# Transformer decoder layer: latent self-attention, cross-attention, top-two expert feed-forward

A Trainium2 kernel in raw Bass, and a series of changes to it. Each change is traced through the code, then its result is given.

Five engines each run one instruction stream over B = 2 rows of NT = 8 token tiles, and counting semaphores order them; most thresholds on the families `s`, `v`, `rt`, `w` and `e` start from `CREDIT`. A first pass normalizes X, projects it to queries, keys and values, splits the queries into six bf16 parts in QX, transposes these through PSUM and copies them into QT. Causal attention then walks a build-time list `order`, shared by the Tensor, Scalar and Vector engines, in which score maxima, their transposes, exponentials, value products and projections of neighbouring items interleave across the eight PSUM banks. A second pass makes queries in the same way for cross-attention on the context. Finally tokens are routed to two experts each, scattered into sorted order through DRAM, run through the experts and combined into the output.

## The inputs

The reference program's inputs, by name, type and shape:

~~~text
x: float32 [2, 1024, 256]
ctx_1024: float32 [2, 77, 256]
L0_attn_Wc_down: float32 [256, 128]
L0_attn_Wq_up: float32 [128, 256]
L0_attn_Wkv_up: float32 [128, 32]
L0_attn_Wc_proj: float32 [256, 256]
L0_xattn_W_qkv: float32 [256, 768]
L0_xattn_b_qkv: float32 [768]
L0_xattn_W_out: float32 [256, 256]
L0_xattn_b_out: float32 [256]
L0_ffn_gate_w: float32 [14, 256]
L0_ffn_w1: float32 [14, 256, 512]
L0_ffn_b1: float32 [14, 512]
L0_ffn_w2: float32 [14, 512, 256]
L0_ffn_b2: float32 [14, 256]
~~~

## The kernel

This version passes the check below. Parts that the changes do not touch are left out, as marked.

~~~python
from contextlib import ExitStack
import concourse.bass as bass
from concourse import mybir
ALU = mybir.AluOpType
ACT = mybir.ActivationFunctionType
BF16 = mybir.dt.bfloat16
F16 = mybir.dt.float16
U32 = mybir.dt.uint32
I32 = mybir.dt.int32
F32 = mybir.dt.float32
AX_X = mybir.AxisListType.X
P = 128
EPS = 1e-5
CREDIT = 1
BIG = -1.0e30
UP = 64.0
SPLIT = 6
def decoder_layer(nc, x, ctx_in, w_down, w_qup, w_kvup, w_proj, w_qkv, b_qkv, w_out, b_out,
                  gate_w, w1, b1, w2, b2, out):
    B, T, D = x.shape
    S = ctx_in.shape[1]
    E, _, F = w1.shape
    HD = w_kvup.shape[1] // 2
    H = D // HD
    LAT = w_down.shape[1]
    C = D // P
    FC = F // P
    NT = T // P
    N = B * NT
    KQ = SPLIT * HD
    KM = KQ + 3
    HV = HD + 1
    HG = 4
    G = H // HG
    SCALE = float(HD) ** -0.5
    SP = 80
    NX = (2 * T * B + E * (P - 1)) // P
    NX += (NX + 1) % 2
    LEVELS = T * B // P
    WPE = C * F
    assert LAT == P and WPE == FC * D and KQ <= 96 and HG * P == 512 and S <= SP
    EARLY = 8
    ZERO = [(k, min(k + 2 * WPE // D, NX)) for k in range(0, NX, 2 * WPE // D)]
    with ExitStack() as stack:
        def sb(name, shape, dt=F32):
            return stack.enter_context(nc.sbuf_tensor(name, shape, dt))
        def sem(name):
            return stack.enter_context(nc.semaphore(name))
        ps = stack.enter_context(nc.psum_tensor("ps", [P, 8, 512], F32))
        def bank(k):
            return ps[:, k, :]
        X = sb("X", [P, N, D])
        WORDS = E * 2 * WPE
        BIGBUF = sb("BIGBUF", [P, WORDS])
# ... lines 55 to 70 left out
        QT = place([N, H, P], BF16)
        QF = place([NT, D + 2 * HD])
        QX = place([2, H, SPLIT, HD], BF16)
        qrest = place([H, HD])
        KX = place([NT, KQ + 16], BF16)
        KX2 = place([B, H, KQ + 16], BF16)[0:S]
        KV2 = place([B, 2 * D])[0:S]
        KT = place([B, T], BF16)
        LT = place([T])
# ... lines 80 to 84 left out
        XN = sb("XN", [P, NT, D])
        XT = sb("XT", [P, C, T])
        ARENA = sb("ARENA", [P, E * D])
        PR = ARENA[:, 0:3 * 2 * 512].rearrange("p (a u t) -> p a u t", a=3, u=2)
        YN = ARENA[:, 3 * 2 * 512:3 * 2 * 512 + 2 * D].rearrange("p (a d) -> p a d", a=2)
        b2all = ARENA[:].rearrange("p (e d) -> p e d", e=E)
        STG = [sb("STG", [P, 2 * WPE])[:], XN[:].rearrange("p n d -> p (n d)")]
        XN3 = sb("XN3", [P, N, D])
        taken[0] = 0
        CX = place([B, D], src=XN3)[0:S]
        CT = place([B, C, S], src=XN3)
# ... lines 96 to 99 left out
        VX = place([N, 32], src=XN3)
# ... lines 101 to 118 left out
        KTBUF = sb("KTBUF", [P, 1, B * H * SP // 2])
# ... lines 120 to 124 left out
        MP = sb("MP", [P, 2, 3, H], BF16)
        MT = sb("MT", [3 * H, 2, P], BF16)
        rinv = sb("rinv", [P, 2, H])
        YF = XT[:, 0, :].rearrange("p (a t) -> p a t", a=2)
        YT = sb("YT", [P, 2, C, P])
# ... lines 130 to 164 left out
        TE = sb("TE", [1, NX], I32)
        teh = sb("teh", [1, NX])
        TE3 = sb("TE3", [1, NX], I32)
        XG = XN[:, 0:2, :]
        X16 = XN[:, 2:4, :].rearrange("p a d -> p (a d)").bitcast(F16).rearrange("p (a h c t) -> p a h c t", a=2, h=2, c=C)
        YS = XN[:, 4:6, :]
        HF = XT[:, 0, :].rearrange("p (a f) -> p a f", a=2)
        H16 = XT[:, 1, :].bitcast(F16).rearrange("p (a h f) -> p a h f", a=2, h=2)
        RET = BIGBUF[:, 0:2 * N * D].rearrange("p (k n d) -> p k n d", k=2, n=N)
        FINAL = BIGBUF[:, 2 * N * D:3 * N * D].rearrange("p (n d) -> p n d", n=N)
        XS = nc.dram_tensor("sorted_in", (NX * P, D), F32, kind="Internal").ap()
        YD = nc.dram_tensor("sorted_out", (NX * P, D), F32, kind="Internal").ap()
# ... lines 177 to 213 left out
        LEAD = 2
        def max_tiles(i):
            keys = (i + 1) * P
            head = min(keys, 512)
            hb = 512 // head
            tiles = [(h, hb, 0, head, 0) for h in range(0, H, hb)]
            if keys > 512:
                hb = 512 // (keys - 512)
                tiles += [(h, hb, 512, keys - 512, 1) for h in range(0, H, hb)]
            return tiles
        def pairs(i):
            units = [(g, j) for j in range(i + 1) for g in range(G)]
            return [units[k:k + 2] for k in range(0, len(units), 2)]
        def schedule():
            order = []
            for n in range(min(LEAD, N)):
                order += [("max", n, k) for k in range(len(max_tiles(items[n][1])))] + [("mt", n, 0)]
            flat = [(n, p) for n in range(N) for p in range(len(pairs(items[n][1])))]
            order += [("st",) + flat[0]]
            for q, (n, p) in enumerate(flat):
                np_ = len(pairs(items[n][1]))
                maxima = []
                if n + LEAD < N:
                    m = [("max", n + LEAD, k) for k in range(len(max_tiles(items[n + LEAD][1])))]
                    maxima = m[len(m) * p // np_:len(m) * (p + 1) // np_]
                if n > 0 and p == 0:
                    order += [("yf", n - 1, 0)]
                order += maxima[:1]
                if q + 1 < len(flat) and flat[q + 1][0] == n:
                    order += [("st",) + flat[q + 1]]
                order += maxima[1:]
                if q + 1 < len(flat) and flat[q + 1][0] != n:
                    order += [("st",) + flat[q + 1]]
                order += [("pv", n, p)]
                if n > 0 and p == 0 and n - 1 + LEAD < N:
                    order += [("mt", n - 1 + LEAD, 0)]
                if n > 0:
                    after = [("ytr", n - 1, 0), ("yt", n - 1, 0), ("proj", n - 1, 0)]
                    if p > 0:
                        order += after[p - 1:p]
                    if p == np_ - 1:
                        order += after[p:]
            return order + [("yf", N - 1, 0), ("ytr", N - 1, 0), ("yt", N - 1, 0), ("proj", N - 1, 0)]
        order = schedule()
        ring = [o for o in order if o[0] in ("max", "mt")]
        ring_at = {o: k for k, o in enumerate(ring)}
        def maxima_to(r):
            return sum(o[0] == "max" for o in ring[:r + 1])
        def chunks(i):
            return 2 if (i + 1) * P > 512 else 1
# ... lines 264 to 269 left out
        def _(sp):
# ... lines 271 to 276 left out
            for n in range(N):
                sp.wait_ge(mt_ready, n + 1)
                b, i = items[n]
                for k in range(3):
                    sp.dma_start(QT[KQ + k:KQ + k + 1, b * NT + i, :, :],
                                 MT[k * H:(k + 1) * H, n % 2, :]).then_inc(mrows[n % 2], 16)
            sp.wait_ge(zeroed, 16 * len(ZERO))
            sp.wait_ge(v["xn_transposed"], CREDIT + N)
            for a in range(2):
# ... lines 286 to 308 left out
            def load(u, c):
                if not isinstance(u, int) or u * 2 + c >= 2:
                    sp.wait_ge(e["xg_transposed"], CREDIT + u * 2 + (c - 1))
                sp.dma_start(XG[:, c % 2, :], XS[bass.ds((u * 2 + c) * P, P)]).then_inc(xg_loaded[c % 2], 16)
            def store(u, c):
                sp.wait_ge(e["y_ready"], CREDIT + u * 2 + (c + 1))
                sp.dma_start(YD[bass.ds((u * 2 + c) * P, P)], YS[:, c % 2, :]).then_inc(ys_stored[c % 2], 16)
# ... lines 316 to 332 left out
        def _(pool):
            chain = [0]
            def link(ins):
                chain[0] += 1
                ins.then_inc(pool_chain, 1)
                pool.wait_ge(pool_chain, chain[0])
            def stepper(b, base, per):
                local = [0]
                def step(ins):
                    local[0] += 1
                    assert local[0] <= per
                    ins.then_inc(pool_chain, 1)
                    pool.wait_ge(pool_chain, b * per + (base + local[0]))
                return step
# ... lines 347 to 375 left out
            with pool.Fori(0, B) as b:
                pool.wait_ge(s["var_ready"], CREDIT + b + 1)
                nc.gpsimd.tensor_tensor(rstd[:, :], ve[:, :], halfneg[:, 0:NT], ALU.pow).then_inc(s["rstd_ready"], 1)
                step = stepper(b, base, NT)
                for i in range(NT):
                    q = QF[:, i, 0:D].rearrange("p (h d) -> p h d", h=H)
                    xq = QX[:, i % 2]
                    pool.wait_ge(s["qf_ready"], CREDIT + b * NT + (i + 1))
                    pool.wait_ge(s["qx_ready"], CREDIT + b * NT + i)
                    pool.wait_ge(s["qh_ready"], CREDIT + b * NT + (i + 1))
                    step(nc.gpsimd.tensor_tensor(qrest[:], q, xq[:, :, 0, :], ALU.subtract))
                    pool.wait_ge(s["qm_ready"], CREDIT + b * NT + (i + 1))
                    nc.gpsimd.tensor_tensor(xq[:, :, 5, :], qrest[:], xq[:, :, 3, :],
                                            ALU.subtract).then_inc(s["qx_ready"], 1)
            chain[0] += B * NT
            def context_parts(b):
                pool.wait_ge(s["kv2_ready"], CREDIT + b + 1)
                k = KV2[:, b, 0:D].rearrange("p (h d) -> p h d", h=H)
                part = [KX2[:, b, :, q * HD:(q + 1) * HD] for q in range(SPLIT)]
                for q in (3, 5):
                    nc.gpsimd.tensor_copy(part[q], k)
                link(nc.gpsimd.tensor_copy(part[0], k))
                link(nc.gpsimd.tensor_tensor(krest2[:], k, part[0], ALU.subtract))
                nc.gpsimd.tensor_copy(part[4], krest2[:])
                link(nc.gpsimd.tensor_copy(part[1], krest2[:]))
                nc.gpsimd.tensor_copy(V2X[:, b, :, 0:HD], KV2[:, b, D:2 * D].rearrange("p (h d) -> p h d", h=H))
                nc.gpsimd.tensor_tensor(part[2], krest2[:], part[1], ALU.subtract).then_inc(s["kx2_ready"], 1)
            for n in range(N):
                if chunks(items[n][1]) == 1:
                    pool.wait_ge(smax_free, maxima_to(ring_at[("max", n, len(max_tiles(items[n][1])) - 1)]))
                else:
                    pool.wait_ge(nm_ready, sum(chunks(i) == 2 for _, i in items[:n + 1]))
                if n >= 2:
                    pool.wait_ge(mt_ready, n - 1)
                m = nm[:, n % 2, :]
                link(nc.gpsimd.tensor_copy(MP[:, n % 2, 0, :], m))
                link(nc.gpsimd.tensor_tensor(mrest[:], m, MP[:, n % 2, 0, :], ALU.subtract))
                link(nc.gpsimd.tensor_copy(MP[:, n % 2, 1, :], mrest[:]))
                nc.gpsimd.tensor_tensor(MP[:, n % 2, 2, :], mrest[:], MP[:, n % 2, 1, :],
                                        ALU.subtract).then_inc(mp_ready, 1)
                if n in (4, 6):
                    context_parts((n - 4) // 2)
            with pool.Fori(0, B) as b:
                step = stepper(b, chain[0], NT)
                pool.wait_ge(v["var_ready"], CREDIT + b + 1)
                nc.gpsimd.tensor_tensor(rstd[:, :], ve[:, :], halfneg[:, 0:NT], ALU.pow).then_inc(v["rstd_ready"], 1)
                for i in range(NT):
                    q = QF[:, i, 0:D].rearrange("p (h d) -> p h d", h=H)
                    xq = QX[:, i % 2]
                    pool.wait_ge(v["qf_ready"], CREDIT + b * NT + (i + 1))
                    pool.wait_ge(v["qx_ready"], CREDIT + b * NT + i)
                    pool.wait_ge(v["qh_ready"], CREDIT + b * NT + (i + 1))
                    step(nc.gpsimd.tensor_tensor(qrest[:], q, xq[:, :, 0, :], ALU.subtract))
                    pool.wait_ge(v["qm_ready"], CREDIT + b * NT + (i + 1))
                    nc.gpsimd.tensor_tensor(xq[:, :, 5, :], qrest[:], xq[:, :, 3, :],
                                            ALU.subtract).then_inc(v["qx_ready"], 1)
            chain[0] += B * NT
            with pool.Fori(0, B) as b:
                step = stepper(b, chain[0], 2 * NT)
                for i in range(NT):
                    pool.wait_ge(v["smax_free"], CREDIT + b * NT + (i + 1))
                    pool.wait_ge(v["mt_ready"], CREDIT + b * NT + max(i - 1, 0))
                    m = nm[:, i % 2, :]
                    pool.wait_ge(v["mp_ready"], CREDIT + b * NT + i)
                    step(nc.gpsimd.tensor_tensor(MP[:, i % 2, 0, :], m, zerosH[:], ALU.add))
                    nc.gpsimd.tensor_tensor(mrest[:], m, MP[:, i % 2, 0, :], ALU.subtract)
                    step(nc.gpsimd.tensor_tensor(MP[:, i % 2, 1, :], m, MP[:, i % 2, 0, :], ALU.subtract))
                    nc.gpsimd.tensor_tensor(MP[:, i % 2, 2, :], mrest[:], MP[:, i % 2, 1, :],
                                            ALU.subtract).then_inc(v["mp_ready"], 1)
            chain[0] += B * 2 * NT
            pool.wait_ge(v["qt_ready"], CREDIT + N)
            for k in range(E - EARLY):
                pool.wait_ge(stg_loaded[k % 2], 32 * (k // 2 + 1))
                nc.gpsimd.tensor_scalar(W16[:, EARLY + k, :, 0, :], STG[k % 2].rearrange("p (m x) -> p m x", m=2), UP, None,
                                        ALU.mult).then_inc(w["hi_ready"], 1)
            for b in range(B):
                row = slice(b * NT, (b + 1) * NT)
                pool.wait_ge(rt["var_ready"], CREDIT + b + 1)
                nc.gpsimd.tensor_tensor(rstd3[:, row], ve3[:, row], halfneg[:, 0:NT], ALU.pow).then_inc(rt["rstd_ready"], 1)
            pool.wait_ge(slot_ready, 1)
            pool.wait_ge(zeroed, 16 * len(ZERO))
            for n in range(N):
                for k in range(2):
                    nc.gpsimd.indirect_dma_start(XS, bass.IndirectOffsetOnAxis(slot[:, k, n:n + 1], 0), XN3[:, n, :],
                                                 None).then_inc(scattered, 16)
            for a in range(2):
                pool.wait_ge(ys_stored[a], CREDIT + 16 * ((NX + 1 - a) // 2))
            for n in range(N):
                for k in range(2):
# ... lines 465 to 468 left out
        def _(act):
            def apart(a):
                nc.scalar.copy(scratch_act[:, a:a + 1], ones_act[:])
            def first_parts(b, i, sems):
                act.wait_ge(sems["qx_transposed"], CREDIT + b * NT + max(i - 1, 0))
                nc.scalar.copy(QX[:, i % 2, :, 0:3, :],
                               bank(3 + i % 2)[:, 0:D].rearrange("p (h d) -> p h d", h=H).unsqueeze(2)
                               .to_broadcast([P, H, 3, HD])).then_inc(sems["qh_ready"], 1)
            act.dma_start(wdown[:], w_down.rearrange("(c p) n -> p c n", p=P)).then_inc(s["w_loaded"], 16)
            act.dma_start(wqkvup[:, 0:D], w_qup).then_inc(s["w_loaded"], 16)
# ... lines 479 to 515 left out
            for kind, n, k in order:
                if kind == "mt":
                    act.wait_ge(smax_full, ring_at[(kind, n, k)] + 1)
                    if n >= 2:
                        act.wait_ge(mrows[n % 2], 48 * (n // 2))
# ... lines 521 to 526 left out
                        act.wait_ge(pv_done, q - 2)
                    nc.scalar.activation(PR[:, q % 3, :, :], ps[:, 2 * (q % 2):2 * (q % 2) + 2, :], ACT.Exp,
                                         scale=SCALE).then_inc(p_ready, 1)
                elif kind == "yf":
                    act.wait_ge(pv_done, pair_at[(n, len(pairs(items[n][1])) - 1)] + 1)
                    if n >= 2:
                        act.wait_ge(yf_turned, n - 1)
# ... lines 534 to 545 left out
            with act.Fori(0, B) as b:
                for i in range(NT):
                    act.wait_ge(v["xn_transposed"], CREDIT + b * NT + (i + 1))
                    act.wait_ge(v["q_done"], CREDIT + b * NT)
                    nc.scalar.copy(XT[:, :, i * P:(i + 1) * P],
                                   bank(i % 2)[:, 0:C * P].rearrange("p (c t) -> p c t", c=C)).then_inc(v["xt_ready"], 1)
                for i in range(NT):
                    act.wait_ge(v["q_done"], CREDIT + b * NT + (i + 1))
# ... lines 554 to 598 left out
            def turn(u, c):
                act.wait_ge(e["xg_transposed"], CREDIT + u * 2 + (c + 1))
                if not isinstance(u, int) or u * 2 + c >= 2:
                    act.wait_ge(e["up_done"], CREDIT + u * 2 + (c - 1))
                nc.scalar.activation(X16[:, c % 2, 0, :, :], bank(c % 2)[:, 0:D].rearrange("p (c t) -> p c t", c=C), ACT.Copy,
                                     scale=UP).then_inc(e["xh_ready"], 1)
# ... lines 605 to 629 left out
        def _(dve):
            chain = [0]
            def link(ins):
                chain[0] += 1
                ins.then_inc(dve_chain, 1)
                dve.wait_ge(dve_chain, chain[0])
            def apart():
                nc.vector.memset(scratch[:], 0.0)
            nc.vector.memset(ones_act[:], 1.0)
            nc.vector.memset(STG[0], 0.0).then_inc(zeros_ready, 1)
            def middle_parts(b, i, sems):
                dve.wait_ge(sems["qh_ready"], CREDIT + b * NT + (i + 1))
                nc.vector.tensor_tensor(QX[:, i % 2, :, 3:5, :],
                                        QF[:, i, 0:D].rearrange("p (h d) -> p h d", h=H).unsqueeze(2).to_broadcast([P, H, 2, HD]),
                                        QX[:, i % 2, :, 0:2, :], ALU.subtract).then_inc(sems["qm_ready"], 1)
            dve.wait_ge(s["consts"], 1)
            dve.wait_ge(x_loaded[0], 16)
            LINKS = 5
            with dve.Fori(0, B) as b:
                local = [0]
                def step(ins):
                    local[0] += 1
                    ins.then_inc(dve_chain, 1)
                    dve.wait_ge(dve_chain, b * LINKS + local[0])
# ... lines 654 to 659 left out
                step(ins)
                nc.vector.tensor_scalar(ve[:, :], mv[:, :, 1], EPS, None, ALU.add).then_inc(s["var_ready"], 1)
                dve.wait_ge(s["rstd_ready"], CREDIT + b + 1)
                for i in range(NT):
                    dve.wait_ge(s["xn_transposed"], CREDIT + b * NT)
                    nc.vector.tensor_scalar(XN[:, i:i + 1, :], X[:, bass.ds(b * NT + i, 1), :], mv[:, i, 0:1], rstd[:, i:i + 1],
                                            ALU.subtract, ALU.mult).then_inc(s["xn_ready"], 1)
                middle_parts(b, 0, s)
                for i in range(NT):
                    if i + 1 < NT:
                        middle_parts(b, i + 1, s)
                    if i == NT - 2:
# ... lines 672 to 681 left out
                        nc.vector.tensor_copy(VX[:, bass.ds(b * NT, NT), 0:HD], QF[:, :, D + HD:D + 2 * HD])
                        nc.vector.tensor_tensor(part[2], krest[:], part[1], ALU.subtract).then_inc(s["kx_ready"], 1)
                    dve.wait_ge(s["qx_transposed"], CREDIT + b * NT + (i + 1))
                    nc.vector.tensor_copy(QT[0:KQ, bass.ds(b * NT + i, 1), :, :],
                                          ps[:, (6, 0)[i % 2]:(8, 2)[i % 2], :].bitcast(BF16)[0:KQ].rearrange("p a (h t) -> p (a h) t", t=P)
                                          ).then_inc(s["qt_ready"], 1)
                assert local[0] == LINKS
                dve.wait_ge(x_loaded[1], 16)
                dve.wait_ge(s["kx_transposed"], CREDIT + b + 1)
                nc.vector.tensor_copy(KT[0:KM, bass.ds(b, 1), :], bank(5).bitcast(BF16)[0:KM, :]).then_inc(s["kt_ready"], 1)
            chain[0] = B * LINKS
            for kind, n, k in order:
                b, i = items[n]
                if kind == "max":
                    h0, nh, s0, ns, c = max_tiles(i)[k]
# ... lines 697 to 703 left out
                    ins = nc.vector.tensor_reduce(dst, bank(4 + r % 2)[:, 0:nh * ns].rearrange("p (h s) -> p h s", h=nh),
                                                  AX_X, ALU.max, negate=True)
                    ins.then_inc(smax_free, 1)
                    if last and two:
                        dve.wait_ge(smax_free, maxima_to(r))
                        nc.vector.tensor_tensor(nm[:, n % 2, :], nmx[:, n % 2, 0, :], nmx[:, n % 2, 1, :],
                                                ALU.min).then_inc(nm_ready, 1)
                elif kind == "ytr":
# ... lines 712 to 717 left out
                    nc.vector.tensor_tensor(YN[:, n % 2, :].rearrange("p (g a d) -> p a g d", g=G, a=HG), y[:, :, :, 0:HD],
                                            ri.unsqueeze(3).to_broadcast([P, HG, G, HD]), ALU.mult).then_inc(yn_ready, 1)
                elif kind == "proj":
                    t = b * NT + i
                    dve.wait_ge(proj_done, n + 1)
                    nc.vector.tensor_tensor(X[:, t, :], X[:, t, :], bank(6 + n % 2)[:, D:2 * D],
                                            ALU.add).then_inc(x1_ready, 1)
            def stepper(b, base, per):
                local = [0]
                def step(ins):
                    local[0] += 1
                    assert local[0] <= per
                    ins.then_inc(dve_chain, 1)
                    dve.wait_ge(dve_chain, b * per + (base + local[0]))
                return step
            def norm(b, step, sems, before, to):
                if True:
                    for i in range(NT):
                        ins = nc.vector.bn_stats(stats[:, i, :], X[:, bass.ds(b * NT + i, 1), :])
                    step(ins)
                    apart()
                    for i in range(NT):
                        ins = nc.vector.bn_aggr(mv[:, i, :], stats[:, i, :])
                    step(ins)
                    nc.vector.tensor_scalar(ve[:, :], mv[:, :, 1], EPS, None, ALU.add).then_inc(sems["var_ready"], 1)
                    dve.wait_ge(sems["rstd_ready"], CREDIT + b + 1)
                    dve.wait_ge(before[0], CREDIT + before[1])
                    for i in range(NT):
                        nc.vector.tensor_scalar(to(b, i), X[:, bass.ds(b * NT + i, 1), :], mv[:, i, 0:1],
                                                rstd[:, i:i + 1], ALU.subtract, ALU.mult).then_inc(sems["xn_ready"], 1)
            dve.wait_ge(x1_ready, N)
            with dve.Fori(0, B) as b:
                norm(b, stepper(b, chain[0], 2), v, (v["xn_transposed"], b * NT), lambda b, i: XN[:, i:i + 1, :])
                middle_parts(b, 0, v)
                for i in range(NT):
                    if i + 1 < NT:
                        middle_parts(b, i + 1, v)
                    dve.wait_ge(v["qx_transposed"], CREDIT + b * NT + (i + 1))
                    nc.vector.tensor_copy(QT[0:KQ, bass.ds(b * NT + i, 1), :, :],
                                          ps[:, (6, 0)[i % 2]:(8, 2)[i % 2], :].bitcast(BF16)[0:KQ].rearrange("p a (h t) -> p (a h) t", t=P)
                                          ).then_inc(v["qt_ready"], 1)
            chain[0] += B * 2
            with dve.Fori(0, B) as b:
                for i in range(NT):
                    dve.wait_ge(v["smax_full"], CREDIT + b * NT + (i + 1))
                    dve.wait_ge(v["mp_ready"], CREDIT + b * NT + max(i - 1, 0))
                    nc.vector.tensor_reduce(nm[:, i % 2, 0:12].rearrange("p (a h) -> p a h", a=2),
                                            ps[:, 3 * (i % 2):3 * (i % 2) + 2, 0:6 * S].rearrange("p a (h s) -> p a h s", s=S),
                                            AX_X, ALU.max, negate=True)
                    nc.vector.tensor_reduce(nm[:, i % 2, 12:16], bank(3 * (i % 2) + 2)[:, 0:4 * S].rearrange("p (h s) -> p h s", s=S),
                                            AX_X, ALU.max, negate=True).then_inc(v["smax_free"], 1)
            def variances(b):
                for t in range(b * NT, (b + 1) * NT):
                    ins = nc.vector.bn_aggr(mv3[:, t, :], stats3[:, t, :])
                link(ins)
                row = slice(b * NT, (b + 1) * NT)
                nc.vector.tensor_scalar(ve3[:, row], mv3[:, row, 1], EPS, None, ALU.add).then_inc(rt["var_ready"], 1)
            for i in range(N + 4):
                if i < N:
                    nc.vector.tensor_tensor(X[:, i, :], X[:, i, :], bout[:], ALU.add)
                if 2 <= i <= N + 1:
# ... lines 779 to 785 left out
                    nc.vector.tensor_tensor(YN[:, t % 2, :].rearrange("p (a g d) -> p a g d", g=G, a=HG), y[:, :, :, 0:HD],
                                            ri.unsqueeze(3).to_broadcast([P, HG, G, HD]), ALU.mult).then_inc(v["yn_ready"], 1)
                if i % 2 == 0 and 4 <= i < 4 + 2 * (E - EARLY):
                    k = (i - 4) // 2
                    dve.wait_ge(w["hi_ready"], CREDIT + k + 1)
                    nc.vector.scalar_tensor_tensor(out=W16[:, EARLY + k, :, 1, :], in0=STG[k % 2].rearrange("p (m x) -> p m x", m=2),
                                                   scalar=UP, in1=W16[:, EARLY + k, :, 0, :], op0=ALU.mult,
                                                   op1=ALU.subtract).then_inc(w["lo_ready"], 1)
                if i >= 4:
                    t = i - 4
                    dve.wait_ge(v["proj_done"], CREDIT + t + 1)
                    nc.vector.tensor_tensor(X[:, t, :], X[:, t, :], bank(t % 4)[:, D:2 * D],
                                            ALU.add).then_inc(v["x2_ready"], 1)
                if i >= 5:
                    t = i - 5
                    dve.wait_ge(v["x2_ready"], CREDIT + t + 1)
                    ins = nc.vector.bn_stats(stats3[:, t, :], X[:, t, :])
                    if t == NT - 1:
                        link(ins)
                        variances(0)
            dve.wait_ge(v["x2_ready"], CREDIT + N)
            link(nc.vector.bn_stats(stats3[:, N - 1, :], X[:, N - 1, :]))
            variances(1)
            for t in range(N):
                if t % NT == 0:
                    dve.wait_ge(rt["rstd_ready"], CREDIT + t // NT + 1)
                nc.vector.tensor_scalar(XN3[:, t, :], X[:, t, :], mv3[:, t, 0:1], rstd3[:, t:t + 1],
                                        ALU.subtract, ALU.mult).then_inc(rt["xn_ready"], 1)
            def wide(a):
                return a.unsqueeze(2).to_broadcast([P, N, E])
            l3 = bank(2)[:, 0:N * E].rearrange("p (n e) -> p n e", e=E)
            dve.wait_ge(rt["lg_done"], CREDIT + N)
            link(nc.vector.tensor_reduce(lmax[:], l3, AX_X, ALU.max))
            nc.vector.tensor_tensor(lg[:], l3, wide(lmax[:]), ALU.subtract).then_inc(rt["lg_ready"], 1)
            dve.wait_ge(rt["ex_ready"], CREDIT + 1)
            link(nc.vector.tensor_reduce(lsum[:], ex[:], AX_X, ALU.add))
            link(nc.vector.reciprocal(lmax[:], lsum[:]))
# ... lines 823 to 873 left out
            def turn(u, c):
                dve.wait_ge(e["xh_ready"], CREDIT + u * 2 + (c + 1))
                nc.vector.scalar_tensor_tensor(out=X16[:, c % 2, 1, :, :], in0=bank(c % 2)[:, 0:D].rearrange("p (c t) -> p c t", c=C),
                                               scalar=UP, in1=X16[:, c % 2, 0, :, :], op0=ALU.mult,
                                               op1=ALU.subtract).then_inc(e["xl_ready"], 1)
            def hidden(u, c):
                dve.wait_ge(e["hh_ready"], CREDIT + u * 2 + (c + 1))
                nc.vector.scalar_tensor_tensor(out=H16[:, c % 2, 1, :], in0=HF[:, c % 2, :], scalar=UP, in1=H16[:, c % 2, 0, :],
                                               op0=ALU.mult, op1=ALU.subtract).then_inc(e["hl_ready"], 1)
            def give(u, c):
                ex_ = dve.value_load(TE[0:1, bass.ds(u * 2 + c, 1)], min_val=0, max_val=E - 1)
                dve.wait_ge(e["down_done"], CREDIT + u * 2 + (c + 1))
                if not isinstance(u, int) or u * 2 + c >= 2:
                    dve.wait_ge(ys_stored[c % 2], CREDIT + u * 16 + 16 * (c // 2))
                nc.vector.scalar_tensor_tensor(out=YS[:, c % 2:c % 2 + 1, :], in0=bank(4 + c % 2)[:, 0:D].unsqueeze(1),
                                               scalar=1.0 / (UP * UP), in1=b2all[:, bass.ds(ex_, 1), :],
                                               op0=ALU.mult, op1=ALU.add).then_inc(e["y_ready"], 1)
# ... lines 891 to 906 left out
            for g in range(4):
# ... lines 908 to 914 left out
                link(nc.vector.tensor_scalar(FINAL[:, group, :], FINAL[:, group, :], 100.0, -100.0, ALU.min, ALU.max))
                nc.vector.tensor_tensor(FINAL[:, group, :], FINAL[:, group, :], X[:, group, :], ALU.add).then_inc(fin_ready, 1)
        @block.tensor
        def _(pe):
# ... lines 919 to 932 left out
            with pe.Fori(0, B) as b:
                for i in range(NT):
                    pe.wait_ge(s["xn_ready"], CREDIT + b * NT + (i + 1))
                    pe.wait_ge(s["xt_ready"], CREDIT + b * NT + max(i - 1, 0))
                    if i == 0:
                        pe.wait_ge(s["qt_ready"], CREDIT + b * NT)
                    for c in range(C):
                        ins = tr(bank(i % 2)[:, c * P:(c + 1) * P], XN[:, i, c * P:(c + 1) * P], ident[:])
                    ins.then_inc(s["xn_transposed"], 1)
                    if i % 4 == 3:
                        g = i // 4
                        pe.wait_ge(s["xt_ready"], CREDIT + b * NT + (i + 1))
                        pe.wait_ge(s["lat_ready"], CREDIT + b * 2 + g)
                        for c in range(C):
                            ins = mm(bank(2), wdown[:, c, :], XT[:, c, g * 512:(g + 1) * 512], start=c == 0, stop=c == C - 1)
                        ins.then_inc(s["lat_done"], 1)
                for i in range(NT + 1):
                    if i < NT:
                        pe.wait_ge(s["lat_ready"], CREDIT + b * 2 + (i // 4 + 1))
                        pe.wait_ge(s["qh_ready"], CREDIT + b * NT + max(i - 1, 0))
                        mm(bank(3 + i % 2)[:, 0:D + 2 * HD], LT[:, i * P:(i + 1) * P], wqkvup[:], start=True,
                           stop=True).then_inc(s["qkv_done"], 1)
                    if i >= 1:
                        t = i - 1
                        pe.wait_ge(s["qx_ready"], CREDIT + b * NT + (t + 1))
                        pe.wait_ge(s["qt_ready"], CREDIT + b * NT + max(t - 1, 0))
                        if t == 1:
                            pe.wait_ge(s["xt_ready"], CREDIT + b * NT + NT)
                        for h in range(H):
                            ins = tr(bank((6, 0)[t % 2] + h // 8).bitcast(BF16)[0:KQ, (h % 8) * P:(h % 8 + 1) * P],
                                     QX[:, t % 2, h, :, :].rearrange("p r d -> p (r d)"), identb[:])
                        ins.then_inc(s["qx_transposed"], 1)
                pe.wait_ge(s["kx_ready"], CREDIT + b + 1)
                pe.wait_ge(s["kt_ready"], CREDIT + b)
                for i in range(NT):
                    ins = tr(bank(5).bitcast(BF16)[0:KM, i * P:(i + 1) * P], KX[:, i, 0:KM], identb[:])
                ins.then_inc(s["kx_transposed"], 1)
            pe.wait_ge(s["qt_ready"], CREDIT + N)
            for b in range(B):
                mm(bank(b)[0:S, :], ones1[0:1, 0:S], bqkv[0:1, D:3 * D], start=True, stop=False)
                for c in range(C):
                    ins = mm(bank(b)[0:S, :], CT[:, b, c, :], wqkv[:, c, D:3 * D], start=False, stop=c == C - 1)
                ins.then_inc(s["kv2_done"], 1)
            pe.wait_ge(s["kv2_ready"], CREDIT + B)
            pe.wait_ge(s["kt_ready"], CREDIT + B)
            pe.wait_ge(s["qh_ready"], CREDIT + N)
            for kind, n, k in order:
                b, i = items[n]
                t = b * NT + i
                r = ring_at.get((kind, n, k))
                if r is not None and r >= 2:
                    prev = ring[r - 2]
                    if prev[0] == "max":
                        pe.wait_ge(smax_free, maxima_to(r - 2))
                    else:
                        pe.wait_ge(mt_ready, prev[1] + 1)
# ... lines 989 to 1034 left out
                elif kind == "proj":
# ... lines 1036 to 1038 left out
                    ins.then_inc(proj_done, 1)
            pe.wait_ge(x1_ready, N)
            pe.wait_ge(p_ready, len(pair_at))
            for b in range(B):
                pe.wait_ge(s["kx2_ready"], CREDIT + b + 1)
# ... lines 1044 to 1047 left out
            with pe.Fori(0, B) as b:
                for i in range(NT):
                    pe.wait_ge(v["xn_ready"], CREDIT + b * NT + (i + 1))
                    pe.wait_ge(v["xt_ready"], CREDIT + b * NT + max(i - 1, 0))
                    if i == 0:
                        pe.wait_ge(v["qt_ready"], CREDIT + b * NT)
                    for c in range(C):
                        ins = tr(bank(i % 2)[:, c * P:(c + 1) * P], XN[:, i, c * P:(c + 1) * P], ident[:])
                    ins.then_inc(v["xn_transposed"], 1)
                for i in range(NT + 1):
                    if i < NT:
                        pe.wait_ge(v["xt_ready"], CREDIT + b * NT + (i + 1))
                        pe.wait_ge(v["qh_ready"], CREDIT + b * NT + max(i - 1, 0))
                        mm(bank(3 + i % 2)[:, 0:D], ones1[0:1, :], bqkv[0:1, 0:D], start=True, stop=False)
                        for c in range(C):
# ... lines 1063 to 1065 left out
                    if i >= 1:
                        t = i - 1
                        pe.wait_ge(v["qx_ready"], CREDIT + b * NT + (t + 1))
                        pe.wait_ge(v["qt_ready"], CREDIT + b * NT + max(t - 1, 0))
                        if t == 1:
                            pe.wait_ge(v["xt_ready"], CREDIT + b * NT + NT)
                        for h in range(H):
                            ins = tr(bank((6, 0)[t % 2] + h // 8).bitcast(BF16)[0:KQ, (h % 8) * P:(h % 8 + 1) * P],
                                     QX[:, t % 2, h, :, :].rearrange("p r d -> p (r d)"), identb[:])
                        ins.then_inc(v["qx_transposed"], 1)
            pe.wait_ge(v["qt_ready"], CREDIT + N)
            pe.wait_ge(v["xt_ready"], CREDIT + N)
            pe.wait_ge(v["qh_ready"], CREDIT + N)
            with pe.Fori(0, B) as b:
                for i in range(NT + 2):
                    if i < NT:
                        pe.wait_ge(v["qt_ready"], CREDIT + b * NT + (i + 1))
                        pe.wait_ge(v["smax_free"], CREDIT + b * NT + max(i - 1, 0))
                        for h in range(H):
                            ins = mm(bank(3 * (i % 2) + h // 6)[:, (h % 6) * S:(h % 6 + 1) * S],
# ... lines 1086 to 1089 left out
                    if i >= 2:
                        t = i - 2
                        pe.wait_ge(v["mp_ready"], CREDIT + b * NT + (t + 1))
                        pe.wait_ge(v["mt_ready"], CREDIT + b * NT + max(t - 1, 0))
                        mm(bank(6 + t % 2)[0:3 * H, 0:P], MP[:, t % 2, :, :].rearrange("p k h -> p (k h)"),
                           identb[:], start=True, stop=True).then_inc(v["mt_full"], 1)
            pe.wait_ge(v["mt_ready"], CREDIT + N)
            pe.wait_ge(v["smax_free"], CREDIT + N)
            for i in range(N + 4):
                if i < N:
# ... lines 1100 to 1166 left out
            def turn(u, c):
                pe.wait_ge(xg_loaded[c % 2], u * 16 + 16 * (c // 2 + 1))
                if not isinstance(u, int) or u * 2 + c >= 2:
                    pe.wait_ge(e["xl_ready"], CREDIT + u * 2 + (c - 1))
                for k in range(C):
                    ins = tr(bank(c % 2)[:, k * P:(k + 1) * P], XG[:, c % 2, k * P:(k + 1) * P], ident[:])
                ins.then_inc(e["xg_transposed"], 1)
            PARTS = ((0, 0), (0, 1), (1, 0))
            def experts(u, c):
                x3 = pe.value_load(TE3[0:1, bass.ds(u * 2 + c, 1)], min_val=0, max_val=E ** 3 - 1)
                return [x3 % E, (x3 // E) % E, x3 // (E * E)]
            def hidden(u, c, ex_):
                pe.wait_ge(e["xl_ready"], CREDIT + u * 2 + (c + 1))
                if not isinstance(u, int) or u * 2 + c >= 2:
                    pe.wait_ge(e["act_ready"], CREDIT + u * 2 + (c - 1))
                for f in range(FC):
                    for q, (a, b) in enumerate(PARTS):
                        for k in range(C):
                            ins = mm(bank(2 + c % 2)[:, f * P:(f + 1) * P],
                                     W16[:, bass.ds(ex_, 1), 0, a, k * F + f * P:k * F + (f + 1) * P].rearrange("p e x -> p (e x)"),
                                     X16[:, c % 2, b, k, :], start=f == 0 and q == 0 and k == 0,
                                     stop=q == 2 and k == C - 1, skip_group_check=True)
                ins.then_inc(e["up_done"], 1)
            def give(u, c, ex_):
                pe.wait_ge(e["hl_ready"], CREDIT + u * 2 + (c + 1))
                if not isinstance(u, int) or u * 2 + c >= 2:
                    pe.wait_ge(e["y_ready"], CREDIT + u * 2 + (c - 1))
                for f in range(FC):
                    for q, (a, b) in enumerate(PARTS):
                        ins = mm(bank(4 + c % 2)[:, 0:D], H16[:, c % 2, a, f * P:(f + 1) * P],
                                 W16[:, bass.ds(ex_, 1), 1, b, f * D:(f + 1) * D].rearrange("p e x -> p (e x)"),
                                 start=f == 0 and q == 0, stop=f == FC - 1 and q == 2)
                ins.then_inc(e["down_done"], 1)
# ... lines 1200 to 1217 left out
_INS = ['x', 'ctx_1024', 'L0_attn_Wc_down', 'L0_attn_Wq_up', 'L0_attn_Wkv_up', 'L0_attn_Wc_proj', 'L0_xattn_W_qkv',
        'L0_xattn_b_qkv', 'L0_xattn_W_out', 'L0_xattn_b_out', 'L0_ffn_gate_w', 'L0_ffn_w1', 'L0_ffn_b1', 'L0_ffn_w2',
        'L0_ffn_b2']
_OUTS = [((2, 1024, 256), 'float32')]
def kernel(**inputs):
# ... lines 1223 to 1228 left out
    for name in _INS:
        a = _np.ascontiguousarray(inputs[name])
        arrays[f"in_{name}_dram"] = a
        args.append(nc.dram_tensor(f"in_{name}_dram", a.shape, _mybir.dt.from_np(a.dtype), kind="ExternalInput").ap())
    for i, (shape, dtype) in enumerate(_OUTS):
        dt = _mybir.dt.from_np(_np.dtype(dtype))
        args.append(nc.dram_tensor(f"out_{i}_dram", shape, dt, kind="ExternalOutput").ap())
# ... lines 1236 to 1240 left out
~~~

## The check

Each version is built for the chip and then run in the instruction-level simulator with its race detector on. The run must end, and the outputs must be finite and agree with the reference within bounds. A version can fail by a data race (a PSUM bank conflict among them), a semaphore race, a deadlock, NaN or inf, wrong values, a read of memory that it has not written, or a refusal by the build. The simulator fills memory that was never written with NaN and refuses most reads of bytes that still belong to an earlier tile.

## Change 1, to the kernel above

~~~diff
--- before.py
+++ after.py
@@ -683,7 +683,7 @@
                         nc.vector.tensor_tensor(part[2], krest[:], part[1], ALU.subtract).then_inc(s["kx_ready"], 1)
                     dve.wait_ge(s["qx_transposed"], CREDIT + b * NT + (i + 1))
                     nc.vector.tensor_copy(QT[0:KQ, bass.ds(b * NT + i, 1), :, :],
-                                          ps[:, (6, 0)[i % 2]:(8, 2)[i % 2], :].bitcast(BF16)[0:KQ].rearrange("p a (h t) -> p (a h) t", t=P)
+                                          ps[:, 6:8, :].bitcast(BF16)[0:KQ].rearrange("p a (h t) -> p (a h) t", t=P)
                                           ).then_inc(s["qt_ready"], 1)
                 assert local[0] == LINKS
                 dve.wait_ge(x_loaded[1], 16)
@@ -754,7 +754,7 @@
                         middle_parts(b, i + 1, v)
                     dve.wait_ge(v["qx_transposed"], CREDIT + b * NT + (i + 1))
                     nc.vector.tensor_copy(QT[0:KQ, bass.ds(b * NT + i, 1), :, :],
-                                          ps[:, (6, 0)[i % 2]:(8, 2)[i % 2], :].bitcast(BF16)[0:KQ].rearrange("p a (h t) -> p (a h) t", t=P)
+                                          ps[:, 6:8, :].bitcast(BF16)[0:KQ].rearrange("p a (h t) -> p (a h) t", t=P)
                                           ).then_inc(v["qt_ready"], 1)
             chain[0] += B * 2
             with dve.Fori(0, B) as b:
@@ -934,8 +934,6 @@
                 for i in range(NT):
                     pe.wait_ge(s["xn_ready"], CREDIT + b * NT + (i + 1))
                     pe.wait_ge(s["xt_ready"], CREDIT + b * NT + max(i - 1, 0))
-                    if i == 0:
-                        pe.wait_ge(s["qt_ready"], CREDIT + b * NT)
                     for c in range(C):
                         ins = tr(bank(i % 2)[:, c * P:(c + 1) * P], XN[:, i, c * P:(c + 1) * P], ident[:])
                     ins.then_inc(s["xn_transposed"], 1)
@@ -955,11 +953,9 @@
                     if i >= 1:
                         t = i - 1
                         pe.wait_ge(s["qx_ready"], CREDIT + b * NT + (t + 1))
-                        pe.wait_ge(s["qt_ready"], CREDIT + b * NT + max(t - 1, 0))
-                        if t == 1:
-                            pe.wait_ge(s["xt_ready"], CREDIT + b * NT + NT)
+                        pe.wait_ge(s["qt_ready"], CREDIT + b * NT + t)
                         for h in range(H):
-                            ins = tr(bank((6, 0)[t % 2] + h // 8).bitcast(BF16)[0:KQ, (h % 8) * P:(h % 8 + 1) * P],
+                            ins = tr(bank(6 + h // 8).bitcast(BF16)[0:KQ, (h % 8) * P:(h % 8 + 1) * P],
                                      QX[:, t % 2, h, :, :].rearrange("p r d -> p (r d)"), identb[:])
                         ins.then_inc(s["qx_transposed"], 1)
                 pe.wait_ge(s["kx_ready"], CREDIT + b + 1)
@@ -967,13 +963,13 @@
                 for i in range(NT):
                     ins = tr(bank(5).bitcast(BF16)[0:KM, i * P:(i + 1) * P], KX[:, i, 0:KM], identb[:])
                 ins.then_inc(s["kx_transposed"], 1)
-            pe.wait_ge(s["qt_ready"], CREDIT + N)
             for b in range(B):
                 mm(bank(b)[0:S, :], ones1[0:1, 0:S], bqkv[0:1, D:3 * D], start=True, stop=False)
                 for c in range(C):
                     ins = mm(bank(b)[0:S, :], CT[:, b, c, :], wqkv[:, c, D:3 * D], start=False, stop=c == C - 1)
                 ins.then_inc(s["kv2_done"], 1)
             pe.wait_ge(s["kv2_ready"], CREDIT + B)
+            pe.wait_ge(s["qt_ready"], CREDIT + N)
             pe.wait_ge(s["kt_ready"], CREDIT + B)
             pe.wait_ge(s["qh_ready"], CREDIT + N)
             for kind, n, k in order:
@@ -1049,8 +1045,6 @@
                 for i in range(NT):
                     pe.wait_ge(v["xn_ready"], CREDIT + b * NT + (i + 1))
                     pe.wait_ge(v["xt_ready"], CREDIT + b * NT + max(i - 1, 0))
-                    if i == 0:
-                        pe.wait_ge(v["qt_ready"], CREDIT + b * NT)
                     for c in range(C):
                         ins = tr(bank(i % 2)[:, c * P:(c + 1) * P], XN[:, i, c * P:(c + 1) * P], ident[:])
                     ins.then_inc(v["xn_transposed"], 1)
@@ -1066,14 +1060,11 @@
                     if i >= 1:
                         t = i - 1
                         pe.wait_ge(v["qx_ready"], CREDIT + b * NT + (t + 1))
-                        pe.wait_ge(v["qt_ready"], CREDIT + b * NT + max(t - 1, 0))
-                        if t == 1:
-                            pe.wait_ge(v["xt_ready"], CREDIT + b * NT + NT)
+                        pe.wait_ge(v["qt_ready"], CREDIT + b * NT + t)
                         for h in range(H):
-                            ins = tr(bank((6, 0)[t % 2] + h // 8).bitcast(BF16)[0:KQ, (h % 8) * P:(h % 8 + 1) * P],
+                            ins = tr(bank(6 + h // 8).bitcast(BF16)[0:KQ, (h % 8) * P:(h % 8 + 1) * P],
                                      QX[:, t % 2, h, :, :].rearrange("p r d -> p (r d)"), identb[:])
                         ins.then_inc(v["qx_transposed"], 1)
-            pe.wait_ge(v["qt_ready"], CREDIT + N)
             pe.wait_ge(v["xt_ready"], CREDIT + N)
             pe.wait_ge(v["qh_ready"], CREDIT + N)
             with pe.Fori(0, B) as b:
~~~

The change keeps every QX transpose in banks 6 and 7, waits on `qt_ready` before each one, and drops or moves the waits that guarded the alternate banks. Two things are to be checked: whether each transpose into banks 6 and 7 follows the QT copy that reads them, and whether the first MP matmul into `bank(6 + t % 2)` follows the last such copy.

Before transpose t of row b the Tensor engine waits for `qt_ready` at `CREDIT + b * NT + t`. Each QT copy adds one, eight per row, and every copy now reads `ps[:, 6:8, :]`. The threshold covers the finished rows and the t earlier copies of this row: 8 for t = 0 of row 1, 13 for t = 5. Copy t - 1 itself needs transpose t - 1 and `middle_parts` of tile t, whose query matmul is issued one trip ahead of transpose t, so the wait closes no circle. Banks 0 and 1 keep the `xt_ready` waits of their remaining reader.

In the first pass, `pe.wait_ge(s["qt_ready"], CREDIT + N)` still stands before the `order` loop. In the second, the first MP matmul comes at i = 2, t = 0, after `smax_free` was awaited at `CREDIT + 1`. That reduction sits on the Vector queue behind all 16 copies. The Trainium skill's page "PSUM — Partial Sum Buffer" makes that queue strict FIFO and an attached increment a completion signal, so bank 6 is free.

Verdict: it passes the check.

Result: the version passed the check.

## Change 2, on top of change 1

~~~diff
--- before.py
+++ after.py
@@ -236,24 +236,21 @@
                 if n + LEAD < N:
                     m = [("max", n + LEAD, k) for k in range(len(max_tiles(items[n + LEAD][1])))]
                     maxima = m[len(m) * p // np_:len(m) * (p + 1) // np_]
-                if n > 0 and p == 0:
-                    order += [("yf", n - 1, 0)]
                 order += maxima[:1]
                 if q + 1 < len(flat) and flat[q + 1][0] == n:
                     order += [("st",) + flat[q + 1]]
                 order += maxima[1:]
+                if n + LEAD < N and p == np_ - 1:
+                    order += [("mt", n + LEAD, 0)]
                 if q + 1 < len(flat) and flat[q + 1][0] != n:
                     order += [("st",) + flat[q + 1]]
                 order += [("pv", n, p)]
-                if n > 0 and p == 0 and n - 1 + LEAD < N:
-                    order += [("mt", n - 1 + LEAD, 0)]
                 if n > 0:
                     after = [("ytr", n - 1, 0), ("yt", n - 1, 0), ("proj", n - 1, 0)]
-                    if p > 0:
-                        order += after[p - 1:p]
+                    order += after[p:p + 1]
                     if p == np_ - 1:
-                        order += after[p:]
-            return order + [("yf", N - 1, 0), ("ytr", N - 1, 0), ("yt", N - 1, 0), ("proj", N - 1, 0)]
+                        order += after[p + 1:]
+            return order + [("ytr", N - 1, 0), ("yt", N - 1, 0), ("proj", N - 1, 0)]
         order = schedule()
         ring = [o for o in order if o[0] in ("max", "mt")]
         ring_at = {o: k for k, o in enumerate(ring)}
@@ -402,7 +399,7 @@
                 nc.gpsimd.tensor_tensor(part[2], krest2[:], part[1], ALU.subtract).then_inc(s["kx2_ready"], 1)
             for n in range(N):
                 if chunks(items[n][1]) == 1:
-                    pool.wait_ge(smax_free, maxima_to(ring_at[("max", n, len(max_tiles(items[n][1])) - 1)]))
+                    pool.wait_ge(smax_free, maxima_to(ring_at[("mt", n, 0)]))
                 else:
                     pool.wait_ge(nm_ready, sum(chunks(i) == 2 for _, i in items[:n + 1]))
                 if n >= 2:
@@ -527,7 +524,7 @@
                         act.wait_ge(pv_done, q - 2)
                     nc.scalar.activation(PR[:, q % 3, :, :], ps[:, 2 * (q % 2):2 * (q % 2) + 2, :], ACT.Exp,
                                          scale=SCALE).then_inc(p_ready, 1)
-                elif kind == "yf":
+                elif kind == "ytr":
                     act.wait_ge(pv_done, pair_at[(n, len(pairs(items[n][1])) - 1)] + 1)
                     if n >= 2:
                         act.wait_ge(yf_turned, n - 1)
~~~

The change moves each "mt" entry of the pair loop to the end of the preceding item's pairs, removes the "yf" entries, and has the Scalar engine fill YF at "ytr". Two things are to be checked: whether every engine can reach its part of "ytr" without waiting on a later entry, and whether `maxima_to(ring_at[("mt", n, 0)])` counts exactly the reductions that complete `nm` for n.

At p = 0 of item n the list receives that pair's "pv" and then `after[0:1]`, which is ("ytr", n - 1, 0). The engines that consume it walk this same list. For item m the Scalar branch waits on `pv_done` through m's last pair, and those entries all stand before item m + 1's first. Its `yf_turned` threshold m - 1 covers items through m - 2, whose "ytr" is two items earlier. `pairs(i)` has 2(i + 1) entries, so "yt" falls at p = 1 and "proj" at p = 2, or through `after[p + 1:]` for a two-pair item. Each appears once, and nothing later is awaited.

Item n + 2's tiles are sliced over item n's pairs, ending at `len(m)`, and its "mt" follows `maxima[1:]` of the last pair. So `ring` holds all of one item's maxima, then its "mt", item by item. `maxima_to(ring_at[("mt", n, 0)])` counts the tiles of items 0 to n and none of n + 1. Each reduction adds one to `smax_free`, so Pool reads `nm` for n once its last tile is reduced.

Verdict: it passes the check.

Result: the version passed the check.

## Change 3, on top of change 1

~~~diff
--- before.py
+++ after.py
@@ -236,12 +236,12 @@
                 if n + LEAD < N:
                     m = [("max", n + LEAD, k) for k in range(len(max_tiles(items[n + LEAD][1])))]
                     maxima = m[len(m) * p // np_:len(m) * (p + 1) // np_]
-                if n > 0 and p == 0:
-                    order += [("yf", n - 1, 0)]
                 order += maxima[:1]
                 if q + 1 < len(flat) and flat[q + 1][0] == n:
                     order += [("st",) + flat[q + 1]]
                 order += maxima[1:]
+                if n + LEAD < N and p == np_ - 1:
+                    order += [("mt", n + LEAD, 0)]
                 if q + 1 < len(flat) and flat[q + 1][0] != n:
                     order += [("st",) + flat[q + 1]]
                 order += [("pv", n, p)]
@@ -527,7 +527,7 @@
                         act.wait_ge(pv_done, q - 2)
                     nc.scalar.activation(PR[:, q % 3, :, :], ps[:, 2 * (q % 2):2 * (q % 2) + 2, :], ACT.Exp,
                                          scale=SCALE).then_inc(p_ready, 1)
-                elif kind == "yf":
+                elif kind == "ytr":
                     act.wait_ge(pv_done, pair_at[(n, len(pairs(items[n][1])) - 1)] + 1)
                     if n >= 2:
                         act.wait_ge(yf_turned, n - 1)
~~~

The change adds an "mt" entry at the last pair of each item n with `n + LEAD < N`, drops the "yf" entry inside the loop, and has the Scalar engine fill YF at "ytr". Two things are to be checked: whether each ("mt", n, 0) occurs once in `ring`, so that `ring_at` and the `mt_ready` counts agree, and whether every engine's loop handles the returned ("yf", N - 1, 0) entry correctly.

For n from 0 to 13 the added line appends ("mt", n + 2, 0) at item n's last pair; the kept line appends the same tuple after item n + 1's first "pv". Each such tuple is in `ring` twice, and `ring_at` keeps the later index. Let the first stand at index a behind M maxima, with q maxima of item n + 3 in between: r = a + q + 1.

With j for item n + 3 and i for n + 1, q is `len(max_tiles(j)) // len(pairs(i))`, at least 4(j + 1) // 2(i + 1). Over items 1, 3, …, 15 either some j is not below i, giving q ≥ 2, or they run 7, 6, …, 0 and 32 // 16 = 2. There `ring[r - 2]` is a maximum behind a. The Tensor engine, at a, waits for `smax_free` at M + q - 1. The Vector engine has M tiles to reduce; the next needs matmuls issued after this wait. Neither moves.

The doubled `mt_ready` increments are a second fault. The returned "yf" entry, with "ytr" now filling YF, is never reached.

Verdict: it deadlocks.

Result: the version deadlocked.

~~~text
DeadlockException: Deadlock detected!
simulate(): machine quiescent with 5 timeline(s) still parked — deadlock:
  Core 0: DVE waits for PE, PE waits for DVE.
  The program has branches, so an instruction said to be still to come may never run.
  Core 0: DVE is stuck at I-3051 (EventSemaphore, just before kernel.py:704): smax_full (Sem132) is 30 and must be >= 32. PE I-4959 (Matmult, kernel.py:997) would add 1, but comes 1 instruction after I-4958, where PE is stuck; 303 more instructions would add to it.
  Core 0: PE is stuck at I-4958 (EventSemaphore, just before kernel.py:997): smax_free (Sem133) is 28 and must be >= 33. DVE I-3052 (TensorReduce, kernel.py:704) would add 1, but comes 1 instruction after I-3051, where DVE is stuck; 275 more instructions would add to it.
[cut]
~~~

## Change 4, on top of change 2

~~~diff
--- before.py
+++ after.py
@@ -524,7 +524,7 @@
                         act.wait_ge(pv_done, q - 2)
                     nc.scalar.activation(PR[:, q % 3, :, :], ps[:, 2 * (q % 2):2 * (q % 2) + 2, :], ACT.Exp,
                                          scale=SCALE).then_inc(p_ready, 1)
-                elif kind == "ytr":
+                elif kind == "yf":
                     act.wait_ge(pv_done, pair_at[(n, len(pairs(items[n][1])) - 1)] + 1)
                     if n >= 2:
                         act.wait_ge(yf_turned, n - 1)
@@ -680,7 +680,7 @@
                         nc.vector.tensor_tensor(part[2], krest[:], part[1], ALU.subtract).then_inc(s["kx_ready"], 1)
                     dve.wait_ge(s["qx_transposed"], CREDIT + b * NT + (i + 1))
                     nc.vector.tensor_copy(QT[0:KQ, bass.ds(b * NT + i, 1), :, :],
-                                          ps[:, 6:8, :].bitcast(BF16)[0:KQ].rearrange("p a (h t) -> p (a h) t", t=P)
+                                          ps[:, (6, 0)[i % 2]:(8, 2)[i % 2], :].bitcast(BF16)[0:KQ].rearrange("p a (h t) -> p (a h) t", t=P)
                                           ).then_inc(s["qt_ready"], 1)
                 assert local[0] == LINKS
                 dve.wait_ge(x_loaded[1], 16)
~~~

The change has the Scalar engine fill YF at "yf" instead of "ytr", and makes the first pass's QT copy alternate between banks 6–7 and 0–1. Two things are to be checked: whether `order` holds a "yf" entry for each item whose YF is read, and whether each QT copy reads the banks into which the matching QX transposes were written.

In the version it starts from, `schedule` appends "max", "mt", "st", "pv", "ytr", "yt" and "proj" entries and returns no "yf". The renamed Scalar branch is therefore never taken, and no item's sums reach YF. That fault belongs to the attention loop, which follows the first pass, so it is not the first one met.

In the first pass every QX transpose goes to `bank(6 + h // 8)`, banks 6 and 7. The edited copy for i = 1 of row 0 reads `ps[:, 0:2, :]`: banks 0 and 1, all 512 fp32 columns of each. The writes that this pass makes there are the XN transposes into `bank(i % 2)[:, 0:C * P]`. With D = 256, C is 2, so they cover columns 0 to 255 and leave 256 to 511, the upper 1 KiB of each bank.

`s["qx_transposed"]` releases the copy once banks 6 and 7 are filled, which says nothing of query parts in banks 0 and 1. The copy takes in PSUM columns that were never written, and the lower half of each bank would give transposed XN in place of query parts.

Verdict: it reads memory that it has not written, or goes out of bounds.

Result: the version read memory that it had not written, or went out of bounds.

~~~text
RuntimeError: Attempt to read data for psum tensor ps (id: 1) accessed memory that's partially uninitialized
~~~

## Change 5, on top of change 1

~~~diff
--- before.py
+++ after.py
@@ -415,10 +415,14 @@
                                         ALU.subtract).then_inc(mp_ready, 1)
                 if n in (4, 6):
                     context_parts((n - 4) // 2)
+            def deviations(b, sems):
+                row = slice(b * NT, (b + 1) * NT)
+                pool.wait_ge(sems["var_ready"], CREDIT + b + 1)
+                nc.gpsimd.tensor_tensor(rstd3[:, row], ve3[:, row], halfneg[:, 0:NT], ALU.pow).then_inc(sems["rstd_ready"], 1)
+            for b in range(B):
+                deviations(b, v)
             with pool.Fori(0, B) as b:
                 step = stepper(b, chain[0], NT)
-                pool.wait_ge(v["var_ready"], CREDIT + b + 1)
-                nc.gpsimd.tensor_tensor(rstd[:, :], ve[:, :], halfneg[:, 0:NT], ALU.pow).then_inc(v["rstd_ready"], 1)
                 for i in range(NT):
                     q = QF[:, i, 0:D].rearrange("p (h d) -> p h d", h=H)
                     xq = QX[:, i % 2]
~~~

The change adds `deviations` on the Pool engine, calls it for every row before the second normalization's loop, and removes that loop's computation of rstd. Two things are to be checked: whether ve3 is written before `deviations` reads it and `norm` reads the reciprocal deviations it needs, and whether both waits on `v["var_ready"]` can be met before Pool begins incrementing `v["qx_ready"]`.

`v["var_ready"]` is raised inside `norm`, by the `tensor_scalar` that writes `ve[:, :]`. `deviations(0, v)` waits for it at `CREDIT + 1` and then reads `ve3[:, row]`, columns 0 to 7 of a different buffer. ve3 is filled by `variances`, which the Vector engine first calls at i = 12 of its later `for i in range(N + 4)` loop. To get there it must pass the QT copies of the second pass, which wait for transposes that need `v["qx_ready"]`, raised by the Pool loop placed behind `deviations`. The write of ve3 is downstream of Pool's read, so Pool reads bytes not yet written. `norm`, moreover, still reads `rstd`, left from row 1 of the first pass.

The second place holds a further fault. `deviations(1, v)` asks for `CREDIT + 2`, which `norm` gives for row 1, after row 0's QT copies; those need the Pool loop that this wait holds back. It is met second, because row 0's increment comes before row 0's copies and sends Pool into the read of ve3.

Verdict: it reads memory that it has not written, or goes out of bounds.

Result: the version read memory that it had not written, or went out of bounds.

~~~text
RuntimeError: Attempt to read data for sbuf tensor ve3 (id: 44) accessed memory that's uninitialized
~~~
